# Decoder layer: reordered tail DMAs on SP, second-unit context clip moved to GpSimd, and the VectorE high/low split of Q and K in two parts

A Trainium2 kernel in raw Bass, reviewed for correctness before it was run.

## The reference

~~~python
import numpy as np
import jax
import jax.numpy as jnp
def _softmax(x, axis=-1):
    return jax.nn.softmax(x, axis=axis)
def _gelu(x):
    return jax.nn.gelu(x, approximate=True)
def _silu(x):
    return jax.nn.silu(x)
def _sigmoid(x):
    return jax.nn.sigmoid(x)
def _layernorm(x, axis=-1, eps=1e-05):
    m = jnp.mean(x, axis=axis, keepdims=True)
    v = jnp.var(x, axis=axis, keepdims=True)
    return (x - m) / jnp.sqrt(v + eps)
def _scatter_add(tgt, idx, src, axis=0):
    return tgt.at[idx].add(src)
def _segment_sum(src, seg, n):
    return jax.ops.segment_sum(src, seg, n)
kernel_name = 'mk_decoder_postln_d1_seqx_r4_79042a'
def setup_inputs(seed: int=0):
    np.random.seed(seed)
    _w = jnp.asarray
    def _rec_inputs():
        import jax
        import jax.numpy as jnp
        _rk = jax.random.key(seed)
        x = -0.000125 + 0.9999 * jax.random.normal(jax.random.fold_in(_rk, 1), (2, 512, 1024), jnp.float32)
        _lenS = 512 - jax.random.randint(jax.random.fold_in(_rk, 7), (2,), 0, max(1, 512 // 4) + 1, jnp.int32)
        _lenS2 = 1024 - jax.random.randint(jax.random.fold_in(_rk, 8), (2,), 0, max(1, 1024 // 4) + 1, jnp.int32)
        _ctx_4096P = jax.random.normal(jax.random.fold_in(_rk, 11), (2, 16, 1024), jnp.float32)
        _ctx_4096c = jax.random.dirichlet(jax.random.fold_in(_rk, 511), 0.3 * jnp.ones((16,), jnp.float32), (2, 1024))
        _ctx_4096t = jnp.einsum('bsk,bkd->bsd', _ctx_4096c, _ctx_4096P)
        _ctx_4096t = _ctx_4096t * jax.lax.rsqrt(jnp.mean(jnp.square(_ctx_4096t)) + 1e-12) * 0.953939
        ctx_4096 = -5.72187e-05 + 0.999849 * (_ctx_4096t + 0.3 * jax.random.normal(jax.random.fold_in(_rk, 611), (2, 1024, 1024), jnp.float32))
        return (x, ctx_4096)
    x, ctx_4096 = _rec_inputs()
    def _L0_attn_setup():
        import jax, jax.numpy as jnp
        import numpy as np
        HEADS = 32
        key = jax.random.key(seed)
        ks = jax.random.split(key, 5)
        H = 1024
        B, S = (2, 512)
        w_scale = 1.0 / np.sqrt(H)
        return {'x': jax.random.normal(ks[0], (B, S, H), dtype=jnp.float32), 'attn_qkvw': jax.random.normal(ks[1], (H, 3 * H), dtype=jnp.float32) * w_scale, 'attn_qkvb': jax.random.normal(ks[2], (3 * H,), dtype=jnp.float32) * 0.02, 'attn_ow': jax.random.normal(ks[3], (H, H), dtype=jnp.float32) * w_scale, 'attn_ob': jax.random.normal(ks[4], (H,), dtype=jnp.float32) * 0.02}
    _L0_attn_all = _L0_attn_setup()
    _L0_attn_in = {k: v for k, v in _L0_attn_all.items() if k in ('attn_qkvw', 'attn_qkvb', 'attn_ow', 'attn_ob')}
    del _L0_attn_all
    def _L0_xattn_setup():
        import jax, jax.numpy as jnp
        import numpy as np
        QMIN = 0.0
        QMAX = 255.0
        def fake_quant(x, scale, zp):
            s = scale.reshape(())
            z = zp.reshape(())
            q = jnp.clip(jnp.round(x / s + z), QMIN, QMAX)
            return (q - z) * s
        key = jax.random.key(seed)
        k1, k2 = jax.random.split(key)
        B, M, K, N = (4, 512, 1024, 1024)
        x1 = jax.random.normal(k1, (B, M, K), dtype=jnp.float32)
        x2 = jax.random.normal(k2, (B, K, N), dtype=jnp.float32)
        x1_scale = jnp.full((1,), 8.0 / 255.0, dtype=jnp.float32)
        x1_zp = jnp.full((1,), 128.0, dtype=jnp.float32)
        x2_scale = jnp.full((1,), 8.0 / 255.0, dtype=jnp.float32)
        x2_zp = jnp.full((1,), 128.0, dtype=jnp.float32)
        return {'x1': x1, 'x2': x2, 'x1_scale': x1_scale, 'x1_zp': x1_zp, 'x2_scale': x2_scale, 'x2_zp': x2_zp}
    _L0_xattn_all = _L0_xattn_setup()
    _L0_xattn_in = {k: v for k, v in _L0_xattn_all.items() if k in ('x1_scale', 'x1_zp', 'x2_scale', 'x2_zp')}
    del _L0_xattn_all
    def _L0_ffn_setup():
        import jax, jax.numpy as jnp
        import numpy as np
        R = 16
        NUM_EXPERTS = 8
        TOP_K = 2
        LORA_ALPHA = 32
        SCALING = LORA_ALPHA / R
        key = jax.random.key(seed)
        ks = jax.random.split(key, 6)
        d_in, d_out = (1024, 1024)
        x = jax.random.normal(ks[0], (4, 512, d_in), dtype=jnp.float32)
        W_base = jax.random.normal(ks[1], (d_out, d_in), dtype=jnp.float32) * 0.02
        b_base = jax.random.normal(ks[2], (d_out,), dtype=jnp.float32) * 0.02
        W_router = jax.random.normal(ks[3], (NUM_EXPERTS, d_in), dtype=jnp.float32) * 0.01
        A = jax.random.normal(ks[4], (NUM_EXPERTS, R, d_in), dtype=jnp.float32) * 0.02
        B = jax.random.normal(ks[5], (NUM_EXPERTS, d_out, R), dtype=jnp.float32) * 0.02
        return {'x': x, 'W_base': W_base, 'b_base': b_base, 'W_router': W_router, 'A': A, 'B': B}
    _L0_ffn_all = _L0_ffn_setup()
    _L0_ffn_in = {k: v for k, v in _L0_ffn_all.items() if k in ('W_base', 'b_base', 'W_router', 'A', 'B')}
    del _L0_ffn_all
    return {'x': x, 'ctx_4096': ctx_4096, 'L0_attn_attn_qkvw': _L0_attn_in['attn_qkvw'], 'L0_attn_attn_qkvb': _L0_attn_in['attn_qkvb'], 'L0_attn_attn_ow': _L0_attn_in['attn_ow'], 'L0_attn_attn_ob': _L0_attn_in['attn_ob'], 'L0_xattn_x1_scale': _L0_xattn_in['x1_scale'], 'L0_xattn_x1_zp': _L0_xattn_in['x1_zp'], 'L0_xattn_x2_scale': _L0_xattn_in['x2_scale'], 'L0_xattn_x2_zp': _L0_xattn_in['x2_zp'], 'L0_ffn_W_base': _L0_ffn_in['W_base'], 'L0_ffn_b_base': _L0_ffn_in['b_base'], 'L0_ffn_W_router': _L0_ffn_in['W_router'], 'L0_ffn_A': _L0_ffn_in['A'], 'L0_ffn_B': _L0_ffn_in['B']}
def reference(x, ctx_4096, L0_attn_attn_qkvw, L0_attn_attn_qkvb, L0_attn_attn_ow, L0_attn_attn_ob, L0_xattn_x1_scale, L0_xattn_x1_zp, L0_xattn_x2_scale, L0_xattn_x2_zp, L0_ffn_W_base, L0_ffn_b_base, L0_ffn_W_router, L0_ffn_A, L0_ffn_B):
    import jax
    import jax.numpy as jnp
    def _L0_attn_ref(x, attn_qkvw, attn_qkvb, attn_ow, attn_ob):
        import jax, jax.numpy as jnp
        import numpy as np
        HEADS = 32
        B, S, H = x.shape
        hd = H // HEADS
        scale = 1.0 / np.sqrt(hd)
        qkv = x @ attn_qkvw + attn_qkvb
        qkv = qkv.reshape(B, S, 3, HEADS, hd)
        q = jnp.transpose(qkv[:, :, 0], (0, 2, 1, 3))
        k = jnp.transpose(qkv[:, :, 1], (0, 2, 1, 3))
        v = jnp.transpose(qkv[:, :, 2], (0, 2, 1, 3))
        scores = jnp.einsum('bhqd,bhkd->bhqk', q, k) * scale
        probs = jax.nn.softmax(scores, axis=-1)
        ctx = jnp.einsum('bhqk,bhkd->bhqd', probs, v)
        ctx = jnp.transpose(ctx, (0, 2, 1, 3)).reshape(B, S, H)
        return ctx @ attn_ow + attn_ob
    def _L0_xattn_ref(x1, x2, x1_scale, x1_zp, x2_scale, x2_zp):
        import jax, jax.numpy as jnp
        import numpy as np
        QMIN = 0.0
        QMAX = 255.0
        def fake_quant(x, scale, zp):
            s = scale.reshape(())
            z = zp.reshape(())
            q = jnp.clip(jnp.round(x / s + z), QMIN, QMAX)
            return (q - z) * s
        q1 = fake_quant(x1, x1_scale, x1_zp)
        q2 = fake_quant(x2, x2_scale, x2_zp)
        return jnp.matmul(q1, q2)
    def _L0_ffn_ref(x, W_base, b_base, W_router, A, B):
        import jax, jax.numpy as jnp
        import numpy as np
        R = 16
        NUM_EXPERTS = 8
        TOP_K = 2
        LORA_ALPHA = 32
        SCALING = LORA_ALPHA / R
        orig_shape = x.shape
        d_in = x.shape[-1]
        x_flat = x.reshape(-1, d_in)
        logits = x_flat @ W_router.T
        probs = jax.nn.softmax(logits, axis=-1)
        topk_probs, topk_idx = jax.lax.top_k(probs, TOP_K)
        topk_probs = topk_probs / jnp.sum(topk_probs, axis=-1, keepdims=True)
        onehot = jax.nn.one_hot(topk_idx, NUM_EXPERTS, dtype=x.dtype)
        combine = jnp.einsum('nk,nke->ne', topk_probs, onehot)
        h = jnp.einsum('nd,erd->ner', x_flat, A)
        hw = h * combine[:, :, None]
        expert_out = jnp.einsum('ner,eor->no', hw, B) * SCALING
        base_out = x_flat @ W_base.T + b_base
        out = base_out + expert_out
        return out.reshape(*orig_shape[:-1], W_base.shape[0])
    x = _layernorm(x + _L0_attn_ref(x, L0_attn_attn_qkvw, L0_attn_attn_qkvb, L0_attn_attn_ow, L0_attn_attn_ob), axis=-1)
    x = _layernorm(x + _L0_xattn_ref(x, ctx_4096, L0_xattn_x1_scale, L0_xattn_x1_zp, L0_xattn_x2_scale, L0_xattn_x2_zp), axis=-1)
    x = _layernorm(x + _L0_ffn_ref(x, L0_ffn_W_base, L0_ffn_b_base, L0_ffn_W_router, L0_ffn_A, L0_ffn_B), axis=-1)
    return x
_drawn_inputs = setup_inputs
def setup_inputs(seed=0):
    import zlib
    import numpy as np
    out = dict(_drawn_inputs(seed))
    spreads = {}
    factors = {'L0_ffn_b_base': 3.319}
    for name, (base, spread) in spreads.items():
        noise = np.random.default_rng([zlib.crc32(name.encode()), seed]).standard_normal(out[name].shape)
        drawn = base * np.exp(spread * noise) if base else spread * noise
        out[name] = jnp.asarray(drawn.astype(out[name].dtype))
    for name, factor in factors.items():
        out[name] = (out[name] * factor).astype(out[name].dtype)
    return out
~~~

## The kernel before

This version passed the check below.

Parts that the change does not touch are left out, as marked.

~~~python
import concourse.bass as bass
from concourse import mybir
from concourse.alu_op_type import AluOpType as ALU
from contextlib import ExitStack
def decoder_layer(nc, xT, x, wqkv, qkvb, ow, ob, ctx_in, scales, wbT, bb, art, bt, out):
    f32, f32r, bf16, f16, u32 = mybir.dt.float32, mybir.dt.float32r, mybir.dt.bfloat16, mybir.dt.float16, mybir.dt.uint32
    ACT = mybir.ActivationFunctionType
    AX = mybir.AxisListType.X
    P = 128
    H = x.shape[1]
    TOK = x.shape[0]
    NB = ctx_in.shape[0]
    S = TOK // NB
    KT = H // P
    HD = 32
    HPG = P // HD
    G = H // P
    QT = S // P
    NS = HPG * QT
    UNITS = G * NB
    SM_SCALE = float(HD) ** -0.5
    NE = 8
    ER = art.shape[2] - NE
    R = ER // NE
    SCALING = 32.0 / R
    EPS = 1e-5
    QMAX = 255.0
    MAGIC = 1.5 * 2.0 ** 23
    PACK_HI2, PACK_LO, SHIFT = HD, 2 * HD, 3 * HD
    NT = TOK // P
    PACK_INC, CLEAR_INC = 6 * 16, 16
    FIRST = KT - 1
    es = ExitStack()
    with es:
        KB = 1024
# ... lines 36 to 106 left out
        banks = [es.enter_context(nc.psum_tensor(f"bank{i}", [P, 512], f32)) for i in range(4)]
        st_pair = es.enter_context(nc.psum_tensor("st_pair", [P, 1024], f32))
        banks += [st_pair[:, 0:512], st_pair[:, 512:1024]]
        banks += [es.enter_context(nc.psum_tensor(f"bank{i}", [P, 512], f32)) for i in range(6, 8)]
        PROJ0, PROJ1, ST0, CTX = 0, 1, 4, 6
        MAX = (2, 3, 7)
        LAST_ACT = 384
# ... lines 114 to 122 left out
        ctx_d = nc.dram_tensor("ctx_scratch", [H, TOK], f32).ap()
        c2_d = nc.dram_tensor("c2_scratch", [NB * KT, P, H], bf16).ap()
        x2_d = nc.dram_tensor("x2_scratch", [TOK, H], f32).ap()
        r_d = nc.dram_tensor("r_scratch", [NS, P], f32).ap()
# ... lines 127 to 140 left out
        sem = {n: es.enter_context(nc.semaphore(n)) for n in names}
        big_in = [[es.enter_context(nc.semaphore(f"big_in{b}_{k}")) for k in range(KT)] for b in range(NB)]
        c2_in = [es.enter_context(nc.semaphore(f"c2_in{b}")) for b in range(NB)]
        wv_in = es.enter_context(nc.semaphore("wv_in"))
        by_parity = {n: [es.enter_context(nc.semaphore(f"{n}_{q}")) for q in range(2)]
                     for n in ("a_in", "xr_in", "x2_in", "x2_out", "o_out")}
        packed = [es.enter_context(nc.semaphore(f"packed{j}")) for j in range(HPG)]
# ... lines 148 to 162 left out
        def divides(s):
            return not isinstance(s, int) or s >= 3
        def score_slot(n, second):
            return 6 + (34 * n + 14) // 15 if second else 2 + (38 * n + 14) // 15
        def transposed_slot(n, third):
            return n % 2 + (8 + 36 * (n // 2) // 7 if third else 2 + 6 * (n // 2))
        def packs(units):
            if isinstance(units, int) and units < 2:
                return PACK_INC * units
# ... lines 172 to 176 left out
        def wait_alone(eng, semaphore, value):
            eng.wait_ge(semaphore, value)
            eng.sem_inc(sem["passed"], 1)
        def bank(i, lo=0, hi=512):
            return banks[i][:, lo:hi]
        @block.sync
        def _(sp):
# ... lines 184 to 196 left out
            def pack(s, par, j, which):
# ... lines 198 to 200 left out
                else:
                    parts = ((kp, 0, k_hi), (kp, PACK_HI2, k_hi), (kp, PACK_LO, k_lo))
                if not isinstance(s, int) or s >= 2:
                    sp.wait_ge(sem["st_mm"], NS * (s - 2) + QT * (j + 1))
                    if which == "q":
                        sp.dma_start(qp[SHIFT:SHIFT + 2, par, j, :].bitcast(f32), qp[SHIFT + 2:SHIFT + 4, par, j, :].bitcast(f32)).then_inc(packed[j], CLEAR_INC)
                for dst, row, src in parts:
                    sp.dma_start(dst[row:row + HD, par, j, :].bitcast(f32), src[rows, :].bitcast(f32)).then_inc(packed[j], 16)
            def load_ow(h, projected):
                sp.wait_ge(sem["proj_done"], projected)
                for k in range(0, KT, KT // 2):
                    sp.dma_start(big_raw[:, h, k:k + KT // 2], ow_v[:, k:k + KT // 2, h * S:(h + 1) * S]).then_inc(big_in[h][k], 16)
            def load_c2(b):
                sp.wait_ge(sem["c2_out"], 16 * KT * (b + 1))
                sp.dma_start(c2[:, b], c2_d[b * KT:(b + 1) * KT].rearrange("k p n -> p k n")).then_inc(c2_in[b], 16)
            def load_tile(n):
# ... lines 217 to 230 left out
            def spread_recip(u):
# ... lines 232 to 234 left out
                for j in range(HPG):
                    sp.dma_start(r_all[j * HD:(j + 1) * HD, :], r_heads[j:j + 1, :].to_broadcast([HD, S])).then_inc(sem["r_in"], 16)
            def store_shift(s, par):
                sp.wait_ge(sem["m_ok"], s)
                if isinstance(s, int) and s == 1:
# ... lines 240 to 243 left out
            def step(s, par, g):
                proj, maxima, finish = stages(s)
                if proj:
                    if not isinstance(s, int) or s >= 1:
                        wait_alone(sp, sem["ctxq_ok"], s)
                    sp.dma_start(c_raw[:, :], ctx_tiles[bass.ds(s, 1)].rearrange("a p n -> (a p) n")).then_inc(sem["ctxq_in"], 16)
                begin = isinstance(s, int) and s == 0
                def load_w():
# ... lines 252 to 254 left out
                    sp.dma_start(w_raw[:].rearrange("p a k c -> p (a k c)"), wq_v[bass.ds(g + 1, 1)].rearrange("a p n -> (a p) n")).then_inc(sem["w_in"], 16)
                if proj and not begin and par == 0 and (not isinstance(s, int) or s < UNITS - 2):
                    load_w()
                if divides(s) and (not isinstance(s, int) or s < UNITS):
                    store_context(s - 3, 1 - par, g - 2 + par)
                if finish:
                    store_recip(s - 2)
                if proj:
                    wait_alone(sp, sem["lo_ok"], 2 * s + 1)
                    early = range(1 if begin else HPG if isinstance(s, int) and s < 2 else 2)
                    for j in early:
                        pack(s, par, j, "q")
                if isinstance(s, int) and s == UNITS - 1:
# ... lines 268 to 271 left out
                if finish:
                    spread_recip(s - 2)
                if proj:
                    if begin:
                        pack(s, par, 1, "q")
                    wait_alone(sp, sem["lo_ok"], 2 * s + 2)
                    if not begin:
                        pack(s, par, 0, "k")
                        pack(s, par, 1, "k")
                    if 2 not in early:
                        pack(s, par, 2, "q")
                if maxima:
                    store_shift(s, par)
                if isinstance(s, int) and s >= UNITS - 2:
                    load_ow(s + 2 - UNITS, 3 * s + 3)
                if proj:
                    pack(s, par, 2, "k")
                    if 3 not in early:
                        pack(s, par, 3, "q")
                    pack(s, par, 3, "k")
                    if begin:
                        load_w()
                if proj:
                    wait_alone(sp, sem["ctxq_ok"], s + 1)
                    sp.dma_start(c2_d[bass.ds(s, 1)].rearrange("a p n -> (a p) n"), c_q[:, :]).then_inc(sem["c2_out"], 16)
                if isinstance(s, int) and s == 1:
                    sp.dma_start(ob_sb[:, :], ob.rearrange("(a n) -> a n", a=1).to_broadcast([P, H])).then_inc(sem["const_w"], 16)
# ... lines 299 to 302 left out
            with sp.Fori(2, G - 1) as g:
                step(2 * g, 0, g)
                step(2 * g + 1, 1, g)
            step(UNITS - 2, 0, G - 1)
            step(UNITS - 1, 1, G - 1)
            def load_residual(n):
                q = n % 2
                if n >= 2:
                    sp.wait_ge(sem["r1_ok"], n - 1)
                sp.dma_start(xres[:, q, :], x[n * P:(n + 1) * P, :]).then_inc(by_parity["xr_in"][q], 16)
            def store_x2(n):
                sp.wait_ge(sem["x2_ok"], n + 1)
                sp.dma_start(x2_d[n * P:(n + 1) * P, :], qtmp[:, n % 2, :]).then_inc(by_parity["x2_out"][n % 2], 16)
            def load_x2(n, par):
                if not isinstance(n, int) or n >= 2:
                    sp.wait_ge(sem["xb_ok"], n - 1)
                    wait_alone(sp, sem["xt_mm"], n - 1)
                if isinstance(n, int):
                    sp.wait_ge(by_parity["x2_out"][par], 16 * (n // 2 + 1))
                sp.dma_start(x2s[:, par, :], x2_d[bass.ds(n * P, P), :]).then_inc(by_parity["x2_in"][par], 16)
            def store(n, par):
                wait_alone(sp, sem["o_ok"], n + 1)
                sp.dma_start(out[bass.ds(n * P, P), :], r3[:, par, :]).then_inc(by_parity["o_out"][par], 16)
            store_context(UNITS - 3, 1, G - 2)
            store_recip(UNITS - 2)
            spread_recip(UNITS - 2)
            for j in range(HPG):
                sp.wait_ge(packed[j], packs(UNITS))
            load_tile(2)
            load_tile(3)
            load_c2(0)
            sp.wait_ge(sem["st_mm"], NS * (UNITS - 1))
            load_residual(0)
            store_shift(UNITS, 0)
            store_recip(UNITS - 1)
            spread_recip(UNITS - 1)
            load_residual(1)
            store_context(UNITS - 1, 1, G - 1)
            load_residual(2)
            load_residual(3)
            sp.wait_ge(sem["ctx_out"], 16 * (UNITS - 1))
            load_tile(4)
            sp.wait_ge(sem["a_mm"], 2)
            load_c2(1)
            load_tile(5)
            load_residual(4)
            for k in range(KT):
                sp.dma_start(wb_raw[0][:, k], wbT[k * P:(k + 1) * P, 0:S]).then_inc(sem["wb_in"], 16)
            sp.dma_start(bt_raw[:, :], bt).then_inc(sem["bt_in"], 16)
            load_tile(6)
            load_residual(5)
            store_x2(0)
            load_tile(7)
            store_x2(1)
            load_x2(0, 0)
            load_residual(6)
            store_x2(2)
            load_x2(1, 1)
            load_residual(7)
            store_x2(3)
            sp.wait_ge(sem["xr_ok"], NT)
            sp.dma_start(bb_sb[:, :], bb.rearrange("(a n) -> a n", a=1).to_broadcast([P, H])).then_inc(sem["bt_in"], 16)
            sp.wait_ge(sem["a_mm"], NT - 1)
            sp.dma_start(art_sb[:, :, :], art).then_inc(sem["art_in"], 16)
            sp.wait_ge(sem["a_half"], NT)
            for k in range(0, KT, KT // 2):
                sp.dma_start(wb_raw[1][:, k:k + KT // 2], wb_v[:, k:k + KT // 2, S:2 * S]).then_inc(sem["wb_in"], 16)
# ... lines 370 to 391 left out
        def _(pe):
# ... lines 393 to 397 left out
            FIRST_HALVES = ((0, 0), (1, 0), (0, 1), (1, 1))
# ... lines 399 to 428 left out
            def step(s, par, g):
                proj, maxima, finish = stages(s)
                first = isinstance(s, int) and s == 0
                second = isinstance(s, int) and s == 1
                def transpose_v():
                    pe.wait_ge(sem["vT_ok"], s)
# ... lines 435 to 443 left out
                def project(n):
                    piece, k = n // KT, n % KT
                    dst = bank(ST0 if (first or second) and piece == 2 else PROJ1 if piece != 1 else PROJ0)
                    if first:
                        if piece == 0:
                            pe.wait_ge(sem["x_lo_ok"], k + 1)
                            pe.wait_ge(sem["wq_lo"], k + 1)
                        elif piece == 1:
                            pe.wait_ge(sem["w_split"], k + 1)
                        elif k == 0:
                            pe.wait_ge(sem["w_split"], FIRST + 2)
                    elif k == 0:
                        pe.wait_ge(sem["w_split"], 3 * g + piece + FIRST)
                        if piece == 0:
                            if isinstance(s, int) and s <= 2:
                                pe.wait_ge(sem["lo_ok"], 2 * s - 1)
                            else:
                                pe.wait_ge(sem["vT_ok"], s)
                        if piece == 1:
                            pe.wait_ge(sem["v_ok"], s)
                        if piece == 2:
                            pe.wait_ge(sem["lo_ok"], 2 * s + 1)
                    if second and piece == 0:
                        pe.wait_ge(sem["x_lo_ok"], KT + k + 1)
                    mm = split_mm(dst, (w_hi[:, piece, k, :], w_lo[:, piece, k, :]),
                                  (big_hi[:, par, k], big_lo[:, par, k]), k, KT - 1)
                    if k == KT - 1:
                        mm.then_inc(sem["proj_done"], 1)
                def score(n):
                    j, t = n // QT, n % QT
                    if t == 0:
                        pe.wait_ge(packed[j], packs(s))
                    if n == 0 and isinstance(s, int) and s == 2:
                        pe.wait_ge(sem["plus_ok"], 3)
# ... lines 478 to 734 left out
        def _(act):
# ... lines 736 to 744 left out
            def step(s, par, g):
# ... lines 746 to 776 left out
                def pack_first_keys(j):
                    rows = slice(j * HD, (j + 1) * HD)
                    for row, src in ((0, k_hi), (PACK_HI2, k_hi), (PACK_LO, k_lo)):
                        act.dma_start(kp[row:row + HD, 0, j, :].bitcast(f32), src[rows, :].bitcast(f32)).then_inc(packed[j], 16)
                if not prev:
                    act.wait_ge(sem["lo_ok"], 2)
# ... lines 783 to 939 left out
            last_step(NT - 1, 1, False)
        @block.gpsimd
        def _(pool):
            def split_w(g_next, piece, done):
                pool.wait_ge(sem["w_in"], 16 * g_next)
                wait_alone(pool, sem["proj_done"], done)
                if piece == 0:
                    nc.gpsimd.tensor_scalar(w_raw[:, 0], w_raw[:, 0], SM_SCALE, 0.0, ALU.mult, ALU.add).then_inc(sem["w_scaled"], 1)
                    wait_alone(pool, sem["w_scaled"], g_next)
                nc.gpsimd.tensor_scalar(w_hi[:, piece], w_raw[:, piece], 1.0, 0.0, ALU.mult, ALU.add).then_inc(sem["w_hi_ok"], 1)
                pool.wait_ge(sem["w_hi_ok"], 3 * g_next + piece + FIRST - 1)
                nc.gpsimd.tensor_tensor(w_lo[:, piece], w_raw[:, piece], w_hi[:, piece].bitcast(f32), ALU.subtract).then_inc(sem["w_split"], 1)
            def split_first_wk(k):
                pool.wait_ge(big_in[0][k], 32)
                nc.gpsimd.tensor_scalar(w_hi[:, 1, k], w_raw[:, 1, k], 1.0, 0.0, ALU.mult, ALU.add).then_inc(sem["w_hi_ok"], 1)
                pool.wait_ge(sem["w_hi_ok"], k + 1)
                nc.gpsimd.tensor_tensor(w_lo[:, 1, k], w_raw[:, 1, k], w_hi[:, 1, k].bitcast(f32), ALU.subtract).then_inc(sem["w_split"], 1)
            nc.gpsimd.memset(ident[:, :], 0.0).then_inc(sem["idb_ok"], 1)
            nc.gpsimd.memset(ones16[:, :], 1.0).then_inc(sem["idb_ok"], 1)
            nc.gpsimd.memset(columns[:, :], 0.0).then_inc(sem["idb_ok"], 1)
            nc.gpsimd.memset(consts[:, 0:1], -0.5).then_inc(sem["idb_ok"], 1)
            nc.gpsimd.iota(iota[:, :], [[1, NE]], channel_multiplier=0, allow_small_or_imprecise_dtypes=True).then_inc(sem["idb_ok"], 1)
            pool.wait_ge(sem["idb_ok"], 5)
            nc.gpsimd.affine_select(out=ident[:, :], in_=ident[:, :], compare_op=ALU.not_equal, fill=1.0,
                                    base=0, pattern=[[-1, P]], channel_multiplier=1).then_inc(sem["idb_ok"], 1)
            pool.wait_ge(sem["idb_ok"], 6)
            nc.gpsimd.tensor_copy(identb[:, :], ident[:, :]).then_inc(sem["const_ok"], 1)
            for k in range(KT):
                split_first_wk(k)
            pool.wait_ge(sem["wv_hi"], 1)
            nc.gpsimd.tensor_tensor(w_lo[:, 2], w_raw[:, 2], w_hi[:, 2].bitcast(f32), ALU.subtract).then_inc(sem["w_split"], 1)
            pool.wait_ge(sem["w_split"], FIRST + 2)
            nc.gpsimd.memset(kp[SHIFT:P, :, :, :].bitcast(f32), 0.0).then_inc(sem["plus_ok"], 1)
            pool.wait_ge(sem["plus_ok"], 1)
            nc.gpsimd.memset(c_sum[:, :, :], 0.0).then_inc(sem["zero_sum"], 1)
            pool.wait_ge(sem["zero_sum"], 1)
            def add_context(s, b):
                wait_alone(pool, sem["ctxq_ok"], s + 1)
                if not isinstance(s, int) or s >= 1:
                    wait_alone(pool, sem["ctx_added"], s)
                nc.gpsimd.tensor_tensor(c_sum[:, b], c_sum[:, b], c_q[:, :], ALU.add).then_inc(sem["ctx_added"], 1)
            def split_ow(h, k):
                pool.wait_ge(big_in[h][k // 4 * 4], 48 - 16 * h)
                nc.gpsimd.tensor_scalar(big_hi[:, h, k], big_raw[:, h, k], 1.0, 0.0, ALU.mult, ALU.add).then_inc(sem["ow_hi"], 1)
                pool.wait_ge(sem["ow_hi"], h * KT + k + 1)
                nc.gpsimd.tensor_tensor(big_lo[:, h, k], big_raw[:, h, k], big_hi[:, h, k].bitcast(f32), ALU.subtract).then_inc(sem["ow_lo"], 1)
            def step(s, par, g, b):
                proj, maxima, finish = stages(s)
                split = proj and par == 1 and (not isinstance(s, int) or s < UNITS - 1)
                second = isinstance(s, int) and s == 1
                if second:
                    split_w(g + 1, 0, 3 * s + 1)
                if proj:
                    if isinstance(s, int) and s == UNITS - 1:
                        for k in range(KT // 2):
                            split_ow(0, k)
                    wait_alone(pool, sem["ctxq_in"], 16 * (s + 1))
                    if isinstance(s, int) and s == 0:
                        pool.wait_ge(sem["sc_ok"], 3)
                    nc.gpsimd.tensor_scalar(c_raw[:, :], c_raw[:, :], sc[:, 6:7], sc[:, 3:4], ALU.mult, ALU.add).then_inc(sem["ctxq_1"], 1)
                    if isinstance(s, int) and s == 0:
                        pool.wait_ge(sem["ctxq_1"], 1)
                        nc.gpsimd.memset(kp[SHIFT:SHIFT + 2, :, :, :].bitcast(f32), 1.0).then_inc(sem["plus_ok"], 1)
                        pool.wait_ge(sem["plus_ok"], 2)
                if split:
                    if not second:
                        split_w(g + 1, 0, 3 * s + 1)
                    split_w(g + 1, 1, 3 * s + 2)
                    if not second:
                        add_context(s, b)
                    split_w(g + 1, 2, 3 * s + 3)
                if proj and (second or not split) and not (isinstance(s, int) and s == UNITS - 1):
                    add_context(s, b)
                if isinstance(s, int) and s == 0:
                    pool.wait_ge(sem["ctx_added"], 1)
                    nc.gpsimd.memset(qp[SHIFT:P, :, :, :].bitcast(f32), 0.0).then_inc(sem["plus_ok"], 1)
                    pool.wait_ge(sem["plus_ok"], 3)
            def split_tile(n):
                home, q, ks = n if n < 2 else 2 + n % 2, n % 2, slice(0, KT - 1)
                pool.wait_ge(by_parity["a_in"][q], 16 * (n // 2 + 1))
                if n == 0:
                    pool.wait_ge(sem["ctxq_ok"], UNITS)
                elif n == 1:
                    pool.wait_ge(sem["proj_done"], 3 * UNITS)
                elif n == 2:
                    pool.wait_ge(sem["pv_mm"], UNITS - 1)
                else:
                    pool.wait_ge(sem["st_mm"], NS * UNITS)
                nc.gpsimd.tensor_scalar(cx_hi[home][:, ks], cx_raw[raw_home(n)][:, ks], 1.0, 0.0, ALU.mult, ALU.add).then_inc(sem["cx_pool"], 1)
                pool.wait_ge(sem["cx_pool"], n + 1)
                nc.gpsimd.tensor_tensor(cx_lo[home][:, ks], cx_raw[raw_home(n)][:, ks], cx_hi[home][:, ks].bitcast(f32), ALU.subtract).then_inc(sem["cx_lo_ok"], 1)
            step(0, 0, 0, 0)
            step(1, 1, 0, 0)
# ... lines 1033 to 1048 left out
            def residual(n):
                if n == 0:
                    pool.wait_ge(sem["const_w"], 16)
                pool.wait_ge(by_parity["xr_in"][n % 2], 16 * (n // 2 + 1))
                nc.gpsimd.tensor_tensor(xres[:, n % 2, :], xres[:, n % 2, :], ob_sb[:, :], ALU.add).then_inc(sem["xr_ok"], 1)
            def rstd(ve, ok, n, row):
                pool.wait_ge(sem[ve], n)
                nc.gpsimd.tensor_tensor(mv[:, row, 2:3], mv[:, row, 1:2], consts[:, 0:1], ALU.pow).then_inc(sem[ok], 1)
            def add_correction(m):
                pool.wait_ge(sem["corr_ok"], m // (NT // 2) + 1)
                pool.wait_ge(sem["qp1"], m + 1)
                nc.gpsimd.tensor_tensor(x1s[m % 4][:, :], x1s[m % 4][:, :], corr[:, m // (NT // 2), :], ALU.add).then_inc(sem["x1c_ok"], 1)
            def split_wb(h, k):
                pool.wait_ge(sem["wb_hi"], h * KT + k + 1)
                nc.gpsimd.tensor_tensor(wb_lo[h][:, k], wb_raw[h][:, k], wb_hi[h][:, k].bitcast(f32), ALU.subtract).then_inc(sem["wb_lo_odd"], 1)
            def add_bias(n, par, i):
                pool.wait_ge(by_parity["x2_in"][par], 16 * (i + 1))
                if not isinstance(n, int) or n >= 2:
                    pool.wait_ge(sem["r3_ok"], n - 1)
                elif n == 1:
                    pool.wait_ge(sem["x1c_ok"], NT)
                nc.gpsimd.tensor_tensor(xb[:, par, :], x2s[:, par, :], bb_sb[:, :], ALU.add).then_inc(sem["xb_ok"], 1)
            def rstd1(n):
                rstd("ve1", "rstd1", n + 1, 3 * (n % 2))
# ... lines 1073 to 1130 left out
        def _(dve):
# ... lines 1132 to 1145 left out
            def quant_constants():
# ... lines 1147 to 1149 left out
                nc.vector.tensor_scalar(sc[:, 5:6], sc[:, 0:1], sc[:, 2:3], None, ALU.mult)
                nc.vector.tensor_scalar(sc[:, 7:8], sc[:, 1:2], 0.0, QMAX, ALU.max, ALU.min)
                nc.vector.tensor_scalar(sc[:, 8:9], sc[:, 3:4], 0.0, QMAX, ALU.max, ALU.min).then_inc(sem["sc_ok"], 1)
                dve.wait_ge(sem["sc_ok"], 1)
                nc.vector.tensor_scalar(sc[:, 7:9], sc[:, 7:9], MAGIC, -MAGIC, ALU.add, ALU.add).then_inc(sem["sc_ok"], 1)
# ... lines 1155 to 1158 left out
                for n in range(2):
                    last = nc.vector.tensor_scalar(consts[:, 1 + n:2 + n], sc[:, 7 + n:8 + n], MAGIC, None, ALU.add)
                last.then_inc(sem["sc_ok"], 1)
                dve.wait_ge(sem["sc_ok"], 4)
            def divide(u):
                dve.wait_ge(sem["r_in"], 16 * HPG * (u + 1))
                dve.wait_ge(sem["pv_mm"], u + 1)
                if isinstance(u, int) and u >= UNITS - 1:
                    dve.wait_ge(sem["ctx_out"], 16 * (u - 1))
                elif not isinstance(u, int) or u >= 1:
                    dve.wait_ge(sem["ctx_out"], 16 * u)
                nc.vector.tensor_tensor(ctxs[:, :], bank(context_bank(u)), r_all[:, :], ALU.mult).then_inc(sem["ctx_ok"], 1)
            def invert_sums(u, q):
                dve.wait_ge(sem["sum_ok"], NS * (u + 1))
                if not isinstance(u, int) or u >= 1:
                    dve.wait_ge(sem["m_mm"], u)
                nc.vector.reciprocal(r_col, l_col[:, q]).then_inc(sem["r_ok"], 1)
            def copy_recip(u):
                last = isinstance(u, int) and u == UNITS - 1
                if last:
                    dve.wait_ge(sem["r_mm"], 1)
                else:
                    dve.wait_ge(sem["m_mm"], u + 1)
                if not isinstance(u, int) or u >= 1:
                    dve.wait_ge(sem["r_out"], 16 * u)
                source = banks[CTX][0:NS, P:2 * P] if last else banks[PROJ0][2 * NS:3 * NS, 0:P]
                nc.vector.tensor_copy(r_row[:, :], source).then_inc(sem["r_row_ok"], 1)
            def step(s, par, g):
                proj, maxima, finish = stages(s)
                begin = isinstance(s, int) and s == 0
                def low(piece):
                    hi, lo = ((q_hi, q_lo), (k_hi, k_lo))[piece]
                    wait_alone(dve, sem["proj_done"], 3 * s + piece + 1)
                    if not isinstance(s, int) or s >= 1:
                        for h in range(HPG):
                            wait_alone(dve, packed[h], packs(s))
                    nc.vector.tensor_scalar(hi[:, :], bank(PROJ1 if piece == 0 else PROJ0),
                                            bias[:, bass.ds(g, 1), piece:piece + 1].rearrange("p a b -> p (a b)"), None, ALU.add).then_inc(sem["hi_ok"], 1)
                    wait_alone(dve, sem["hi_ok"], 2 * s + piece + 1)
                    nc.vector.scalar_tensor_tensor(lo[:, :], bank(PROJ1 if piece == 0 else PROJ0),
                                                   bias[:, bass.ds(g, 1), piece:piece + 1].rearrange("p a b -> p (a b)"),
                                                   hi[:, :].bitcast(f32), ALU.add, ALU.subtract).then_inc(sem["lo_ok"], 1)
                def clip_context(s):
                    dve.wait_ge(sem["ctxq_1"], s + 1)
                    if not isinstance(s, int) or s >= 1:
                        dve.wait_ge(sem["c2_out"], 16 * s)
                    nc.vector.tensor_scalar(c_raw[:, :], c_raw[:, :], 0.0, QMAX, ALU.max, ALU.min).then_inc(sem["ctxq_2"], 1)
                def round_context(s):
                    dve.wait_ge(sem["ctxq_2"], s + 1)
                    if not isinstance(s, int) or s >= 1:
                        dve.wait_ge(sem["ctx_added"], s)
                    nc.vector.tensor_scalar(c_q[:, :], c_raw[:, :], MAGIC, consts[:, 2:3], ALU.add, ALU.subtract).then_inc(sem["ctxq_ok"], 1)
                second = isinstance(s, int) and s == 1
                def copy_v():
                    dve.wait_ge(sem["vt_mm"], s)
                    if not isinstance(s, int) or s >= 3:
                        dve.wait_ge(sem["pv_mm"], s - 2)
                    nc.vector.tensor_copy(v_nat[:, 1 - par].rearrange("p t c -> p (t c)"), bank(PROJ0)).then_inc(sem["v_ok"], 1)
                early = isinstance(s, int) and 1 <= s <= 2
                if maxima and not early:
                    copy_v()
                if divides(s):
                    divide(s - 3)
                for n in range(NS):
                    if maxima:
                        dve.wait_ge(sem["max_mm"], NS * (s - 1) + n + 1)
                        if n == 0 and (not isinstance(s, int) or s >= 2):
                            dve.wait_ge(sem["m_mm"], s - 1)
                        nc.vector.reduce_max(m_col[:, n:n + 1], bank(max_bank(s, n)), AX, negate=True).then_inc(sem["rowmax"], 1)
                    if early and n == 2:
                        copy_v()
                    if proj and n in (5, 11):
                        low(0 if n == 5 else 1)
                    if proj and n == 8 and not begin and not second:
                        clip_context(s)
                    if begin and n == 11:
                        split_x(1, range(KT))
                    if second and n == 2:
                        clip_context(0)
                    if second and n == 3:
                        round_context(0)
                    if proj and n == 13 and not begin and not second:
                        round_context(s)
                if begin:
                    quant_constants()
                if maxima and proj:
                    invert_sums(s - 1, 1 - par)
                if maxima:
                    dve.wait_ge(sem["m_mm"], s)
                    if not isinstance(s, int) or s >= 2:
                        dve.wait_ge(sem["shift_in"], 32 * (s - 1))
                    nc.vector.tensor_copy(m_row[:, 0, :], banks[rows_bank(s)][0:NS, 0:P]).then_inc(sem["m_hi_ok"], 1)
                    dve.wait_ge(sem["m_hi_ok"], s)
                    nc.vector.tensor_tensor(m_row[:, 1, :], banks[rows_bank(s)][0:NS, 0:P], m_row[:, 0, :].bitcast(f32), ALU.subtract).then_inc(sem["m_ok"], 1)
                if maxima and proj:
                    copy_recip(s - 1)
                if second:
                    clip_context(s)
                    round_context(s)
            step(0, 0, 0)
            step(1, 1, 0)
            step(2, 0, 1)
            step(3, 1, 1)
            with dve.Fori(2, G - 1) as g:
                step(2 * g, 0, g)
                step(2 * g + 1, 1, g)
            step(UNITS - 2, 0, G - 1)
            step(UNITS - 1, 1, G - 1)
            step(UNITS, 0, G)
            def column_correction(b):
                dve.wait_ge(sem["cs_mm"], b + 1)
                for h in range(2):
                    last = nc.vector.tensor_scalar(corr[:, b, h * 512:(h + 1) * 512], bank(sum_banks[b][h]), sc[:, 9:10], sc[:, 5:6], ALU.mult, ALU.mult)
                last.then_inc(sem["corr_ok"], 1)
            def split_last_group(n):
                home, cols = n if n < 2 else 2 + n % 2, slice(n * P, (n + 1) * P)
                if n == 3:
                    dve.wait_ge(sem["st_mm"], NS * UNITS)
                nc.vector.tensor_copy(cx_hi[home][:, KT - 1, :], ctxs[:, cols]).then_inc(sem["cx7_hi"], 1)
                dve.wait_ge(sem["cx7_hi"], n + 1)
                nc.vector.tensor_tensor(cx_lo[home][:, KT - 1, :], ctxs[:, cols], cx_hi[home][:, KT - 1, :].bitcast(f32), ALU.subtract).then_inc(sem["cx7_lo"], 1)
            invert_sums(UNITS - 1, 1)
            divide(UNITS - 2)
            dve.wait_ge(sem["ctx_ok"], UNITS - 1)
            split_last_group(0)
            copy_recip(UNITS - 1)
            split_last_group(1)
            split_last_group(2)
# ... lines 1287 to 1292 left out
            def stats(r, row, n, a, b, c):
                for h in range(2):
                    last = nc.vector.bn_stats(st[:, min(row, 1), h, :], r[:, h * 512:(h + 1) * 512])
                last.then_inc(sem[a], 1)
                aggregate(row, n, a, b, c)
            def aggregate(row, n, a, b, c):
                wait_alone(dve, sem[a], n)
                nc.vector.bn_aggr(mv[:, row, 0:2], st[:, min(row, 1)].rearrange("p a b -> p (a b)")).then_inc(sem[b], 1)
                dve.wait_ge(sem[b], n)
                nc.vector.tensor_scalar(mv[:, row, 1:2], mv[:, row, 1:2], EPS, None, ALU.add).then_inc(sem[c], 1)
# ... lines 1303 to 1318 left out
            def quantise(n):
                dve.wait_ge(sem["qp1"], n + 1)
                nc.vector.tensor_scalar(quant[:, :], quant[:, :], QMAX, MAGIC, ALU.min, ALU.add).then_inc(sem["qp2"], 1)
            def row_correction(m):
                dve.wait_ge(sem["c1_ok"], m + 1)
# ... lines 1324 to 1347 left out
            def route(n):
                logits = banks[hidden_bank][:, ER:ER + NE]
                wait_alone(dve, sem["h_mm"], n + 1)
                nc.vector.max(rt[:, 0:8], logits).then_inc(sem["rv1"], 1)
                wait_alone(dve, sem["rv1"], n + 1)
                nc.vector.max_index(ridx[:, :], rt[:, 0:8], logits).then_inc(sem["rv2"], 1)
# ... lines 1354 to 1479 left out
            def last_step(n, par, i, more):
# ... lines 1481 to 1491 left out
                for part, (lo, hi) in enumerate(((0, 512), (512, 768), (768, 1024))):
# ... lines 1493 to 1496 left out
                    source = bank(x2_banks[part - 1], 0, 256) if part else bank(base_banks[par][0])
                    nc.vector.tensor_tensor(r3[:, par, lo:hi], source, xb[:, par, lo:hi], ALU.add).then_inc(sem["r3_half"], 1)
                    dve.wait_ge(sem["r3_half"], part + 1)
                    last = nc.vector.bn_stats(parts[:, part, :], r3[:, par, lo:hi])
# ... lines 1501 to 1531 left out
def kernel(x, ctx_4096, L0_attn_attn_qkvw, L0_attn_attn_qkvb, L0_attn_attn_ow, L0_attn_attn_ob,
# ... lines 1533 to 1537 left out
    P = 128
    B, S, H = x.shape
    G = H // P
# ... lines 1541 to 1554 left out
    E, R, _ = L0_ffn_A.shape
# ... lines 1556 to 1559 left out
    aps = [nc.dram_tensor(f"in_{n}", a.shape, mybir.dt.from_np(a.dtype), kind="ExternalInput").ap() for n, a in arrays.items()]
    out = nc.dram_tensor("out", (B * S, H), mybir.dt.float32, kind="ExternalOutput").ap()
# ... lines 1562 to 1565 left out
~~~

## The change

The change shortens the critical path around the start and end of the attention pipeline. SP sends the last unit's shift rows and reciprocals before it fetches the first half of the quantised context, and GpSimd takes over the clip of the second context tile. On VectorE, `low` becomes `low_hi` and `low_lo`. In the early units a row-maximum can then run between the two parts, and the wait before overwriting the Q/K staging tiles is expressed directly through `PACK_INC`.

~~~diff
--- before.py
+++ after.py
@@ -329,14 +329,14 @@
             for j in range(HPG):
                 sp.wait_ge(packed[j], packs(UNITS))
             load_tile(2)
             load_tile(3)
-            load_c2(0)
+            store_shift(UNITS, 0)
             sp.wait_ge(sem["st_mm"], NS * (UNITS - 1))
             load_residual(0)
-            store_shift(UNITS, 0)
             store_recip(UNITS - 1)
             spread_recip(UNITS - 1)
+            load_c2(0)
             load_residual(1)
             store_context(UNITS - 1, 1, G - 1)
             load_residual(2)
             load_residual(3)
@@ -996,8 +996,12 @@
                     wait_alone(pool, sem["ctxq_in"], 16 * (s + 1))
                     if isinstance(s, int) and s == 0:
                         pool.wait_ge(sem["sc_ok"], 3)
                     nc.gpsimd.tensor_scalar(c_raw[:, :], c_raw[:, :], sc[:, 6:7], sc[:, 3:4], ALU.mult, ALU.add).then_inc(sem["ctxq_1"], 1)
+                    if second:
+                        pool.wait_ge(sem["ctxq_1"], 2)
+                        pool.wait_ge(sem["ctxq_2"], 1)
+                        nc.gpsimd.tensor_scalar(c_raw[:, :], c_raw[:, :], 0.0, QMAX, ALU.max, ALU.min).then_inc(sem["ctxq_2"], 1)
                     if isinstance(s, int) and s == 0:
                         pool.wait_ge(sem["ctxq_1"], 1)
                         nc.gpsimd.memset(kp[SHIFT:SHIFT + 2, :, :, :].bitcast(f32), 1.0).then_inc(sem["plus_ok"], 1)
                         pool.wait_ge(sem["plus_ok"], 2)
@@ -1185,16 +1189,18 @@
                 nc.vector.tensor_copy(r_row[:, :], source).then_inc(sem["r_row_ok"], 1)
             def step(s, par, g):
                 proj, maxima, finish = stages(s)
                 begin = isinstance(s, int) and s == 0
-                def low(piece):
-                    hi, lo = ((q_hi, q_lo), (k_hi, k_lo))[piece]
+                def low_hi(piece):
+                    hi = (q_hi, k_hi)[piece]
                     wait_alone(dve, sem["proj_done"], 3 * s + piece + 1)
                     if not isinstance(s, int) or s >= 1:
                         for h in range(HPG):
-                            wait_alone(dve, packed[h], packs(s))
+                            wait_alone(dve, packed[h], PACK_INC * s)
                     nc.vector.tensor_scalar(hi[:, :], bank(PROJ1 if piece == 0 else PROJ0),
                                             bias[:, bass.ds(g, 1), piece:piece + 1].rearrange("p a b -> p (a b)"), None, ALU.add).then_inc(sem["hi_ok"], 1)
+                def low_lo(piece):
+                    hi, lo = ((q_hi, q_lo), (k_hi, k_lo))[piece]
                     wait_alone(dve, sem["hi_ok"], 2 * s + piece + 1)
                     nc.vector.scalar_tensor_tensor(lo[:, :], bank(PROJ1 if piece == 0 else PROJ0),
                                                    bias[:, bass.ds(g, 1), piece:piece + 1].rearrange("p a b -> p (a b)"),
                                                    hi[:, :].bitcast(f32), ALU.add, ALU.subtract).then_inc(sem["lo_ok"], 1)
@@ -1227,9 +1233,11 @@
                         nc.vector.reduce_max(m_col[:, n:n + 1], bank(max_bank(s, n)), AX, negate=True).then_inc(sem["rowmax"], 1)
                     if early and n == 2:
                         copy_v()
                     if proj and n in (5, 11):
-                        low(0 if n == 5 else 1)
+                        low_hi(0 if n == 5 else 1)
+                    if proj and n in ((6, 12) if early else (5, 11)):
+                        low_lo(0 if n == (6 if early else 5) else 1)
                     if proj and n == 8 and not begin and not second:
                         clip_context(s)
                     if begin and n == 11:
                         split_x(1, range(KT))
@@ -1252,9 +1260,9 @@
                     nc.vector.tensor_tensor(m_row[:, 1, :], banks[rows_bank(s)][0:NS, 0:P], m_row[:, 0, :].bitcast(f32), ALU.subtract).then_inc(sem["m_ok"], 1)
                 if maxima and proj:
                     copy_recip(s - 1)
                 if second:
-                    clip_context(s)
+                    dve.wait_ge(sem["c2_out"], 16)
                     round_context(s)
             step(0, 0, 0)
             step(1, 1, 0)
             step(2, 0, 1)
~~~

## The check

The check is the build for the chip, then a run in the instruction-level simulator with its race detector on. The run must end, and the outputs must be finite and agree with the reference within bounds. The ways it can end:

A. it passes
B. a data race: two accesses to the same memory (SBUF, PSUM or DRAM) that nothing orders, a PSUM bank conflict among them
C. a semaphore race: a wait that different increments can meet, or an increment or clear that is not ordered with a wait and can change what the wait sees
D. deadlock or hang: instructions wait on each other for ever, whether the build finds the cycle, the simulator stops, or the run times out
E. NaN or inf turns up in an output or on the way
F. wrong values: finite, but they differ from the reference by more than the check allows
G. a read of memory that was never written or still holds another tile's data, or an access out of bounds
H. the build refuses the kernel: no space, an operand or instruction that the hardware rules do not allow, or a check of the builder such as low-precision accumulation
I. the chip stops the program with an error

## The review, before the run

**SP tail.** `store_shift(UNITS, 0)` still waits `m_ok >= 16`.
- It writes the odd-parity shift rows. Unit 13's transposed scores, which read them, are already waited for by `pack(15, …)` through `st_mm`, and unit 15's own scores by the `m_ok` wait. The clears are covered by the `packed[j] >= packs(UNITS)` waits just above.
- `load_c2(0)` only moves later. Nothing visible that `m_ok` 16 or `r_row_ok` 16 depends on needs `c2_in[0]`.
- Safe.

**GpSimd clip for s = 1.**
- It waits `ctxq_1 >= 2` (its own producer) and `ctxq_2 >= 1` (VectorE's clip of tile 0), then raises `ctxq_2` to 2.
- VectorE's `round_context(1)` waits `ctxq_2 >= 2`, so the next VectorE increment follows it.
- The `c2_out >= 16` wait from the removed `clip_context(1)` is kept, so `c_q` is not overwritten under its store.
- `c_raw` is reloaded only after `ctxq_ok >= 1`. No cycle appears. Safe.

**Splitting `low`.**
- In s = 1 and 2, `low_lo` runs after `reduce_max` 6 and 12.
- PE's piece 2 needs `lo_ok >= 2s+1`. By `score_slot`, score 6 sits at slot 20 (s = 1) or 18 (s = 2). That is before piece 2, if projections are spaced about two slots apart.
- Score 12 needs the previous unit's packs, not the `lo_ok` that `low_lo(1)` raises.
- PROJ1 stays guarded by `lo_ok`, and `hi_ok` orders the two halves. Safe.

**The `packed` wait, which deserves the least trust.** `wait_alone(dve, packed[h], packs(s))` became `PACK_INC * s`.
- It protects `q_hi`, `q_lo`, `k_hi` and `k_lo` from being overwritten while unit s-1's pack DMAs still read them.
- A unit adds six DMAs of 16 to `packed[j]`, which is 96. From unit 2 on, `pack(..., "q")` also issues the clear with `.then_inc(packed[j], CLEAR_INC)`, another 16.
- The full count for units 0..s-1 is therefore 96s + 16(s-2) for s >= 2. Part of `packs` is not shown, but the increments force this.

| s | full count | new wait | short by |
|---|---|---|---|
| 1 | 96 | 96 | 0 |
| 2 | 192 | 192 | 0 |
| 3 | 304 | 288 | one DMA |
| 6 | 640 | 576 | four DMAs |
| 9 | 976 | 864 | all seven of unit 8 |

At s = 9 the new wait equals the full count of the unit before, so it no longer protects anything.

**Does anything else order them?**
- At n = 5 VectorE has seen `max_mm` for score 5, so PE has passed `packed[0]` and `packed[1]` at `packs(s)`. Heads 2 and 3 are not covered.
- At n = 11 PE's waits still do not cover head 3, since PE waits for `packed[3]` only at score 12.
- SP issues `pack(s-1, 3, …)` near the end of its step, after `m_ok`, so those DMAs are recent.
- Being on the same SP queue does not order their increments on `packed[j]`. The Trainium skill's "DMA: Bandwidth & Descriptors" page says completion is not FIFO per issuing engine, and that a shared semaphore can reach a count before a given DMA has landed. The kernel's per-slot semaphores (`big_in{b}_{k}`, `by_parity`) reflect that rule.

**First failure.**
- In the unrolled `step(3, 1, 1)`, VectorE waits for `packed[2] >= 288`. Six of unit 2's seven unordered increments are enough, and any six will do.
- The seventh increment is unordered with the wait.
- Right after, `low_hi(0)` may write `q_hi` rows that a pack DMA is still reading, which is also a data race. The ambiguous wait comes first in program order.
- The damage spreads. `lo_ok` then releases unit 3's packs, whose increments can stand in for a missing one in PE's `packs(3)` wait.

**Other checks.** Shapes, dtypes and immediates of the moved clip are unchanged. Nothing new is read unwritten. Numerics are the same if ordering holds.

Chances: A 6%, B 30%, C 57%, D 2%, E 0%, F 3%, G 1%, H 1%, I 0%.

Forecast: C

## The result

The version failed with a semaphore race.

~~~text
SemaphoreRace: DVE (I-5427) waits for semaphore $254 packed2 >= 288, which can be met by SP (I-272) (incremented it to 208), SP (I-273) (incremented it to 224), SP (I-274) (incremented it to 240), SP (I-275) (incremented it to 256), SP (I-280) (incremented it to 272), SP (I-281) (incremented it to 288) and also by SP (I-273) (incremented it to 224), SP (I-274) (incremented it to 240), SP (I-275) (incremented it to 256), SP (I-280) (incremented it to 272), SP (I-281) (incremented it to 288), SP (I-282) (incremented it to 304): on hardware the wait may pass after either.
~~~

## The repair

A later version passed the same check. Against the failing version:

~~~diff
--- before.py
+++ after.py
@@ -1189,19 +1189,19 @@
                 nc.vector.tensor_copy(r_row[:, :], source).then_inc(sem["r_row_ok"], 1)
             def step(s, par, g):
                 proj, maxima, finish = stages(s)
                 begin = isinstance(s, int) and s == 0
                 def low_hi(piece):
                     hi = (q_hi, k_hi)[piece]
                     wait_alone(dve, sem["proj_done"], 3 * s + piece + 1)
                     if not isinstance(s, int) or s >= 1:
                         for h in range(HPG):
-                            wait_alone(dve, packed[h], PACK_INC * s)
+                            wait_alone(dve, packed[h], packs(s))
                     nc.vector.tensor_scalar(hi[:, :], bank(PROJ1 if piece == 0 else PROJ0),
                                             bias[:, bass.ds(g, 1), piece:piece + 1].rearrange("p a b -> p (a b)"), None, ALU.add).then_inc(sem["hi_ok"], 1)
                 def low_lo(piece):
                     hi, lo = ((q_hi, q_lo), (k_hi, k_lo))[piece]
                     wait_alone(dve, sem["hi_ok"], 2 * s + piece + 1)
                     nc.vector.scalar_tensor_tensor(lo[:, :], bank(PROJ1 if piece == 0 else PROJ0),
                                                    bias[:, bass.ds(g, 1), piece:piece + 1].rearrange("p a b -> p (a b)"),
                                                    hi[:, :].bitcast(f32), ALU.add, ALU.subtract).then_inc(sem["lo_ok"], 1)
                 def clip_context(s):
@@ -1239,33 +1239,33 @@
                         low_lo(0 if n == (6 if early else 5) else 1)
                     if proj and n == 8 and not begin and not second:
                         clip_context(s)
                     if begin and n == 11:
                         split_x(1, range(KT))
                     if second and n == 2:
                         clip_context(0)
                     if second and n == 3:
                         round_context(0)
-                    if proj and n == 13 and not begin and not second:
-                        round_context(s)
                 if begin:
                     quant_constants()
                 if maxima and proj:
                     invert_sums(s - 1, 1 - par)
                 if maxima:
                     dve.wait_ge(sem["m_mm"], s)
                     if not isinstance(s, int) or s >= 2:
                         dve.wait_ge(sem["shift_in"], 32 * (s - 1))
                     nc.vector.tensor_copy(m_row[:, 0, :], banks[rows_bank(s)][0:NS, 0:P]).then_inc(sem["m_hi_ok"], 1)
                     dve.wait_ge(sem["m_hi_ok"], s)
                     nc.vector.tensor_tensor(m_row[:, 1, :], banks[rows_bank(s)][0:NS, 0:P], m_row[:, 0, :].bitcast(f32), ALU.subtract).then_inc(sem["m_ok"], 1)
                 if maxima and proj:
                     copy_recip(s - 1)
+                if proj and not begin and not second:
+                    round_context(s)
                 if second:
                     dve.wait_ge(sem["c2_out"], 16)
                     round_context(s)
             step(0, 0, 0)
             step(1, 1, 0)
             step(2, 0, 1)
             step(3, 1, 1)
             with dve.Fori(2, G - 1) as g:
                 step(2 * g, 0, g)
~~~

## Which parts matter

Each of these was run through the same check:

- only the part of the repair at lines 1198 to 1198 (from `wait_alone(dve, packed[h], PACK_INC * s)`) of the failing version: passed the check
- only the part of the repair at lines 1248 to 1249 (from `if proj and n == 13 and not begin and not second:`) of the failing version: failed with a semaphore race, as before
- only the part of the repair at lines 1263 to 1263 (from `if second:`) of the failing version: failed with a data race ("RaceCondition: Single-core race (core 0) / WRITE(c_q_74) without proper synchronization with prior op READ(c_q_74) which is Pool instruction #47, but this WRITE is only synchronized with Pool instructions through #46. / Prior Instruction I-4731 :  PL TensorTensor out=[dt.float16@c_sum_79_set:[[2048, 128], [1, 1024]]] in=[dt.float16@c_sum_79_set:[[2048, 128], [1, 1024]], dt.bfloat16@c_q_74_set:[[1024, 128], [1, 1024]]] op=AluOpType.add  update:S[ctx_added]++1")

## Why

The fault is one line in `low_hi`: `wait_alone(dve, packed[h], PACK_INC * s)`. Before the change the same wait used `packs(s)`.

**What the wait is for.** `low_hi` and `low_lo` overwrite `q_hi`, `q_lo`, `k_hi` and `k_lo`. The pack DMAs for unit s-1 (SP's, and in unit 0 ScalarE's for some keys) read those tiles and count on `packed[j]`. The wait must hold until all of them have landed.

**The count.**
- Each unit adds six copies of 16, which is 96 (`PACK_INC`).
- From unit 2 on, `pack(..., "q")` first issues a clear, `.then_inc(packed[j], CLEAR_INC)`, for another 16.
- So units 0 to s-1 give 96s + 16(s-2) for s >= 2. At s = 1 and 2 both forms agree.
- At s = 3 the full count is 304 and the new wait asks for 288.

**The message.** 288 is 96 · 3, so the waiter is in `step(3, 1, 1)`. `packed2` stands at 192 after units 0 and 1. Unit 2 then adds the clear (I-272, to 208), three q copies (I-273 to I-275, to 256) and three k copies (I-280 to I-282, to 304).

Those seven increments are not ordered with one another, and six of them reach 288. The tool lists two such sets: one without I-282, one without I-272. After the wait VectorE cannot know which DMA is still in flight.

**Why head 2.** The loop over `h` starts at 0. At n = 5 VectorE has already waited for the score of head 1, and PE waited for `packed[0]` and `packed[1]` at `packs(s)` before those scores. Those two waits are therefore already decided. Head 2 is the first that is not. By n = 11 PE has passed `packed[2]` as well, so the report belongs to `low_hi(0)` at n = 5. This assumes PE raises `max_mm` from the score matmuls; those lines are left out.

The shortfall is 16(s-2). At s = 9 it is 112, all seven DMAs of the previous unit.

**The repair.** Line 1198, back to `packs(s)`, removes the fault, and alone it passed the check. It cures rather than silences. At s = 3 the wait needs all seven increments, and no unit 3 increment can stand in, because SP issues those packs only after the `lo_ok` that VectorE raises after this wait.

The other two parts move `round_context(s)` from n = 13 to after `copy_recip`. They have nothing to do with the fault:
- Deleting the n = 13 call alone failed as before.
- Adding the later call alone gave a data race on `c_q`. The function then runs twice for one unit. The second call's waits (`ctxq_2 >= s + 1`, `ctx_added >= s`) are already met, so nothing orders its write after GpSimd's `add_context(s)`, which reads `c_q` once the first call has raised `ctxq_ok`.

The two parts belong together.

The run with line 1198 alone keeps the SP reorder, the GpSimd clip and the split of `low`, so the check accepts those.

**Not settled.** The hidden rest of `packs` is inferred from the increments. Whether the checker would also have reported a data race on `q_hi` is not run.

## On a chip

It could do harm on a chip: `q_hi` or `q_lo` may be overwritten while a pack DMA still reads it, giving wrong Q rows for a head and no error. This rests on the code and on the Trainium skill's "DMA: Bandwidth & Descriptors" page, which says DMAs on one queue need not complete in order, and that a count shared by several DMAs in flight can be reached before a given one has landed. How often the timing would expose it is not run.

## The review in hindsight

The review named the line, the letter and the exact wait: `step(3, 1, 1)`, `packed[2] >= 288`. The deciding step was to count increments per unit from the `pack` code, clear included, and set 304 against 288. It then asked which heads were already ordered through PE's own wait, which left heads 2 and 3 and explains why the tool did not name `packed0`.

It has a real flaw: "`lo_ok` then releases unit 3's packs, whose increments can stand in for a missing one in PE's `packs(3)` wait." The printed order excludes that.
- Heads 0 and 1 are packed after the `lo_ok` raised past n = 5, when PE has passed their waits.
- Head 2 is packed after the one raised past n = 11, when PE has passed score 11.
- Head 3's packs follow `store_shift(s, par)`, which waits `m_ok >= s`, raised after all sixteen maxima and so after PE's `packed[3]` wait.

The review's own coverage argument, carried on to SP's order, would have shown this. The forecast does not depend on it.

## What to carry to other kernels

When a helper that computes a wait value is replaced by a plain product, add up every increment on that semaphore per trip, including ones that start only after the first trips, and compare at the first trip where the two forms differ. A wait below the full count of several unordered DMAs can be met by different subsets, so it protects none of them in particular. When a call is moved, the deletion and the insertion belong together: here the insertion alone ran the function twice and gave a data race.
